# A change to a kernel

A Trainium2 kernel in raw Bass for eight cores. Each change is traced through the code before it is run; then its result is given, and at the end why.

## The inputs

From the reference program:

~~~python
kernel_name = 'mk_prb_d1_jaxref_1024_f0a4fb'
~~~

The reference program's inputs, by name, type and shape, before any split over the cores:

~~~text
L0_attn_x: float32 [2, 8192, 1024]
L0_attn_norm1_scale: float32 [1024]
L0_attn_norm2_scale: float32 [1024]
L0_attn_w_qkv: float32 [1024, 3072]
L0_attn_w_out: float32 [1024, 1024]
L0_attn_w_gate: float32 [1024, 1024]
L0_attn_b_gate: float32 [1024]
L0_attn_pos_bias: float32 [44, 16]
L0_attn_w_ffn_gate: float32 [1024, 2816]
L0_attn_w_ffn_up: float32 [1024, 2816]
L0_attn_w_ffn_down: float32 [2816, 1024]
L0_attn_offsets: int32 [44]
L0_ffn_w1_w: float32 [4096, 1024]
L0_ffn_w1_s: float32 [4096]
L0_ffn_w2_w: float32 [4096, 1024]
L0_ffn_w2_s: float32 [4096]
L0_ffn_h1_w: float32 [4096, 4096]
L0_ffn_h1_s: float32 [4096]
L0_ffn_h2_w: float32 [4096, 4096]
L0_ffn_h2_s: float32 [4096]
L0_ffn_w3_w: float32 [1024, 4096]
L0_ffn_w3_s: float32 [1024]
~~~

## The kernel

This version passes the check below. Parts that the changes do not touch are left out, as marked.

~~~python
from contextlib import ExitStack
import numpy as np
import ml_dtypes
import concourse.bass as bass
import concourse.mybir as mybir
from concourse.bass_utils import run_bass_kernel_spmd
F32 = mybir.dt.float32
BF16 = mybir.dt.bfloat16
AF = mybir.ActivationFunctionType
ALU = mybir.AluOpType
AX = mybir.AxisListType
BF = ml_dtypes.bfloat16
# ... lines 13 to 18 left out
QT_N = OWN // 128
# ... lines 20 to 38 left out
def _split(offsets):
    desc = sorted((int(o) for o in offsets), reverse=True)
    sparse = [o for o in desc if o > DENSE]
    return desc, sparse, [o for o in desc if o <= DENSE]
def build_nc(offsets):
# ... lines 44 to 51 left out
    def din(name, shape, dt=F32):
        return nc.dram_tensor(name, shape, dt, kind="ExternalInput")
    def dint(name, shape, dt):
        return nc.dram_tensor(name, shape, dt, kind="Internal")
# ... lines 56 to 69 left out
    out_t = nc.dram_tensor("out", [8, 128, OWN], F32, kind="ExternalOutput")
# ... lines 71 to 78 left out
    d_hid = [dint(f"d_hid{r}", [128, 16 * 2048], BF16) for r in range(2)]
    d_gtab = dint("d_gtab", [H, GL], F32)
    d_grep = dint("d_grep", [H, 128, GL], F32)
    ctx = ExitStack()
    def sem(name):
        return ctx.enter_context(nc.semaphore(name))
    def sb(stack, name, shape, dt):
        return stack.enter_context(nc.sbuf_tensor(name, shape, dt))
    def ps(stack, name, shape, dt=F32):
        return stack.enter_context(nc.psum_tensor(name, shape, dt))
    s_cst = sb(ctx, "s_cst", [128, C_N + 3], F32)
    s_ones = sb(ctx, "s_ones", [128, 128], BF16)
    s_id = sb(ctx, "s_id", [128, 128], BF16)
# ... lines 92 to 101 left out
    st0 = ExitStack()
# ... lines 103 to 125 left out
    st0.close()
    st1 = ExitStack()
# ... lines 128 to 147 left out
    s_P = sb(st1, "s_P", [128, 4 * 256], BF16)
    s_PT = sb(st1, "s_PT", [128, 8 * 128], BF16)
# ... lines 150 to 170 left out
    PT3 = s_PT[:, :].rearrange("p (c q) -> p c q", c=8)
# ... lines 172 to 176 left out
    st1.close()
    st2 = ExitStack()
    st3 = ExitStack()
# ... lines 180 to 183 left out
    s_R1 = sb(st3, "s_R1", [128, 32 * 1024], BF16)
# ... lines 185 to 188 left out
    s_rr = [sb(st3, f"s_rr{i}", [128, 512], F32) for i in range(2)]
    st3.close()
    st4 = ExitStack()
    s_rl = [sb(st4, f"s_rl{i}", [128, 1024], F32) for i in range(2)]
    s_ol = [sb(st4, f"s_ol{i}", [128, 1024], F32) for i in range(2)]
    s_os = [sb(st4, f"s_os{i}", [128, 1024], F32) for i in range(2)]
    s_gap = sb(st4, "s_gap", [128, 2048], F32)
    s_hatt = sb(st4, "s_hatt", [128, 22 * OWN], BF16)
    st4.close()
    st2.close()
    st5 = ExitStack()
    s_R0 = sb(st5, "s_R0", [128, 32 * 1024], BF16)
    st5.close()
    R = [s_R0, s_R1]
    hatt = s_hatt[:, :].rearrange("p (c t) -> p c t", c=22)
    xn23 = s_xn2[:, :].rearrange("p (c t) -> p c t", c=8)
    gT3 = [x[:, :].rearrange("p (c t) -> p c t", c=8) for x in s_gT]
    wo3 = s_wo[:, :].rearrange("p (k o) -> p k o", k=8)
    xnb3 = s_xnb[:, :].rearrange("p (c t) -> p c t", c=8)
    r13 = s_r1[:, :].rearrange("p (c t) -> p c t", c=8)
    rq3 = s_rq[:, :].rearrange("p (c t) -> p c t", c=8)
    sp0 = ExitStack()
    p_gm = [ps(sp0, f"p_gm{i}", [128, 512]) for i in range(4)]
    p_s1 = [ps(sp0, f"p_s1{i}", [128, 512]) for i in range(2)]
    p_s2 = [ps(sp0, f"p_s2{i}", [128, 512]) for i in range(2)]
    sp0.close()
    sp1 = ExitStack()
    p_f = [ps(sp1, f"p_f{i}", [128, 1024]) for i in range(2)]
    sp2 = ExitStack()
    p_S = ps(sp2, "p_S", [128, 1024])
# ... lines 219 to 224 stand in the diff
    pA, pB = p_f[0][:, 0:512], p_f[0][:, 512:1024]
    pXY = [p_f[1][:, 0:512], p_f[1][:, 512:1024]]
    q_cst, q_x, q_wm = sem("q_cst"), [sem(f"q_x{i}") for i in range(2)], [sem(f"q_wm{i}") for i in range(8)]
    q_bg, q_bsp = sem("q_bg"), sem("q_bsp")
    q_scat, q_gtab, q_grep = sem("q_scat"), sem("q_gtab"), sem("q_grep")
    q_xn = sem("q_xn")
    q_st = [sem(f"q_st{i}") for i in range(2)]
    q_b = [sem(f"q_b{i}") for i in range(9)]
    q_hs = [sem(f"q_hs{i}") for i in range(3)]
    q_xh = sem("q_xh")
# ... lines 235 to 241 stand in the diff
    q_gu = [sem(f"q_gu{i}") for i in range(2)]
    q_tab, q_gd, q_id = sem("q_tab"), sem("q_gd"), sem("q_id")
    q_xx = [sem(f"q_xx{i}") for i in range(2)]
    q_o1 = [sem(f"q_o1{i}") for i in range(2)]
    q_wo, q_gT, q_xnb, q_r1 = sem("q_wo"), [sem(f"q_gT{i}") for i in range(2)], sem("q_xnb"), sem("q_r1")
    q_fl = [sem(f"q_fl{i}") for i in range(2)]
    q_out = [sem(f"q_out{i}") for i in range(2)]
    t_stat, t_gm, t_f, t_h, t_p = sem("t_stat"), sem("t_gm"), sem("t_f"), sem("t_h"), sem("t_p")
    t_qk, t_av, t_o, t_sr = sem("t_qk"), sem("t_av"), sem("t_o"), sem("t_sr")
    t_tr, t_gt, t_pt = sem("t_tr"), sem("t_gt"), sem("t_pt")
    v_init, v_xb, v_var, v_apl, v_ga = sem("v_init"), sem("v_xb"), sem("v_var"), sem("v_apl"), sem("v_ga")
    v_f, v_e, v_s, v_t, v_p = sem("v_f"), sem("v_e"), sem("v_s"), sem("v_t"), sem("v_p")
    v_att, v_fix, v_fin = sem("v_att"), sem("v_fix"), sem("v_fin")
    v_r1, v_xn2, v_pre = sem("v_r1"), sem("v_xn2"), sem("v_pre")
    a_sq, a_m2, a_ln, a_ev, a_sig = sem("a_sq"), sem("a_m2"), sem("a_ln"), sem("a_ev"), sem("a_sig")
    a_f, a_h, a_p, a_psp, a_ex = sem("a_f"), sem("a_h"), sem("a_p"), sem("a_psp"), sem("a_ex")
    a_qk, a_gt, a_pt = sem("a_qk"), sem("a_gt"), sem("a_pt")
    a_rq, a_rr = sem("a_rq"), sem("a_rr")
    def own(b):
        return b >= HB
    apl_end = []
    n = 0
    for b in range(NB):
        n += 12 if own(b) else 10
        apl_end.append(n)
    gm_evac, gm_first = [], []
    na = nv = 0
    for b in range(NB):
        gm_first.append(len(gm_evac))
        for tt in range(4):
            for w in range(4 if own(b) else 2):
                for half in range(2):
                    if w < 3:
                        na += 1
                        gm_evac.append((a_ev, na))
                    else:
                        nv += 1
                        gm_evac.append((v_ga, nv))
    N_GM, N_EV, N_GA = len(gm_evac), na, nv
    def ev_before(b, tt):
        return 16 * min(b, HB) + 24 * max(0, b - HB) + (6 if own(b) else 4) * tt
    def ga_before(b, tt):
        return 8 * max(0, b - HB) + (2 * tt if own(b) else 0)
    NP = 64
    STEPS = []
    for r in range(2):
        STEPS += [("W", r, j) for j in range(16)] + [("H", r, i) for i in range(32)]
    first_point, n_points = [], 0
    for (kind, _, _) in STEPS:
        first_point.append(n_points)
        n_points += 0 if kind == "W" else 5
    NU = QT_N * 4
    base = [u * n_points // NU for u in range(NU)] + [n_points]
    att_v, att_t, att_a, att_s = {}, {}, {}, {}
# ... lines 296 to 324 stand in the diff
    sp_runs = _runs(sparse)
    def tg(r, oc, w):
        return 64 * r + 2 * oc + w + 1
    OFF = (0, 2)
    occ = [[] for _ in range(9)]
    landed = [0] * 9
    b_w12, free_w12, land_w12 = {}, {}, {}
    b_h, free_h, land_h = {}, {}, {}
    xh_blk, xh_free = [], []
    for r in range(2):
        x_blk = [(OFF[r] + 6 + n) % 9 for n in range(3)]
        xh_blk.append(x_blk)
        xh_free.append([occ[b] for b in x_blk])
        for b in x_blk:
            occ[b] = [(t_f, tg(r, 31, 1))]
        for oc in range(32):
            b = OFF[r] + oc % 6
            b_w12[r, oc], free_w12[r, oc] = b, occ[b]
            landed[b] += 16
            land_w12[r, oc] = (q_b[b], landed[b])
            occ[b] = [(t_f, tg(r, oc, 1))]
        for i in range(32):
            g = 32 * r + i
            gone = [("A11", [(t_h, 7 * g + 1), (v_s, 4 * g + 3)]), ("S1", [(t_h, 7 * g + 2), (v_s, 4 * g + 2)]),
                    ("S2", [(t_h, 7 * g + 3), (v_s, 4 * g + 4)]), ("A21", [(t_h, 7 * g + 4)]),
                    ("A22", [(t_h, 7 * g + 6)]), ("A12", [(t_h, 7 * g + 5), (v_s, 4 * g + 4)]),
                    ("S4", [(t_h, 7 * g + 7)])]
            for k, (what, free) in enumerate(gone):
                b = (OFF[r] + 7 * i + k) % 9
                b_h[g, what], free_h[g, what] = b, occ[b]
                if what[0] == "A":
                    landed[b] += 16
                    land_h[g, what] = (q_b[b], landed[b])
                occ[b] = free
    def a_out(g, what):
        last = g % 32 == 15
        return 5 * g + {"P1": 1, "C11": 2, "C22": 4 if last else 3, "C21": 3 if last else 4, "C12": 5}[what]
# ... lines 362 to 374 left out
    for hf in range(2):
        for oc in range(8):
            sched.append(("w3", hf, oc, n_slab + oc))
        n_slab += 8
    for th in range(2):
        for oc in range(22):
# ... lines 381 to 383 left out
    for oc in range(8):
# ... lines 385 to 389 left out
    for (kind, _, _, _) in sched:
        if kind == "fg":
# ... lines 392 to 396 left out
    G_of = {(k, f, oc): i for i, (k, f, oc, _) in enumerate(sched)}
# ... lines 398 to 400 left out
    def done(kind, f, oc):
        return evac[G_of[(kind, f, oc)]][1]
    def tensor_prog(t):
        def stats(b):
# ... lines 405 to 408 left out
                t.wait_ge(v_apl, apl_end[b - 2])
            t.wait_ge(v_xb, b + 1)
            for c in range(8):
                t.matmul(p_s1[p][:, :], s_ones[:, :], xb3[:, c, :], start=(c == 0), stop=(c == 7))
            t.wait_ge(a_sq, 4 * (b + 1))
            for c in range(8):
                mm = t.matmul(p_s2[p][:, :], s_ones[:, :], sq3[:, c, :], start=(c == 0), stop=(c == 7))
            mm.then_inc(t_stat, 1)
        def project(b):
            p = b & 1
            t.wait_ge(v_apl, apl_end[b])
            gi = gm_first[b]
            for tt in range(4):
                for w in range(4 if own(b) else 2):
                    for half in range(2):
                        if tt == 0 and b in (0, HB):
                            t.wait_ge(q_wm[2 * w + half], 16)
                        if gi >= 4:
                            t.wait_ge(*gm_evac[gi - 4])
                        for kc in range(8):
                            mm = t.matmul(p_gm[gi & 3][:, :], xa3[p][:, kc, tt * 128:(tt + 1) * 128],
                                          wm3[2 * w + half][:, kc, :], start=(kc == 0), stop=(kc == 7))
                        mm.then_inc(t_gm, 1)
                        gi += 1
        stats(0)
        for b in range(NB):
            if b + 1 < NB:
                stats(b + 1)
            project(b)
# ... lines 438 to 445 stand in the diff
            for k, m in enumerate((n, n - 1) if u % 16 == 0 else (n,)):
                t.wait_ge(q_kv[m & 3], 16 * (m // 4 + 1))
                for c in range(2):
                    c0 = 256 + k * 256 + c * 128
                    mm = t.transpose(p_T[:, c0:c0 + 128], s_kvt[m & 3][:, c * 128:(c + 1) * 128], s_id[:, :])
# ... lines 451 to 457 stand in the diff
        def scores(u):
# ... lines 459 to 465 stand in the diff
                    c0 = (h % 2) * 512 + ch * 256 + j * 128
                    mm = t.matmul(p_S[:, c0:c0 + 128], qT3[r0:r0 + 64, ch, :], kT3[(n - 1 + j) & 1][r0:r0 + 64, ch, :],
                                  start=True, stop=True, tile_position=(r0, 0))
# ... lines 469 to 479 stand in the diff
            t.wait_ge(a_pt, u + 1)
            if u:
                t.wait_ge(v_fin, 2 * (u - 1) + 1)
            for h in range(4):
                for j in range(2):
                    mm = t.matmul(p_av[:, h * 64:(h + 1) * 64], PT3[:, 2 * h + j, :],
# ... lines 486 to 503 stand in the diff
                if oc:
                    t.wait_ge(a_f, 32 * r + oc)
                elif r:
                    t.wait_ge(a_h, a_out(31, "C11"))
                    t.wait_ge(v_e, 5 * 31 + 4)
            elif oc:
                t.wait_ge(v_f, 2 * (32 * r + oc))
            elif r:
                t.wait_ge(v_e, 5 * 31 + 5)
            wt = blk[b_w12[r, oc]]
            for kc in range(8):
                xh = blk[xh_blk[r][kc // 2]] if kc < 6 else s_stB[:, :]
                for b in range(2):
                    c0 = (kc & 1) * 1024 + b * 512
                    mm = t.matmul(p_f[w][:, b * 512:(b + 1) * 512], wt[:, w * 1024 + kc * 128:w * 1024 + (kc + 1) * 128],
                                  xh[:, c0:c0 + 512], start=(kc == 0), stop=(kc == 7))
            mm.then_inc(t_f, 1)
        def product(g, bank, what, form, start=True):
            wt = blk[b_h[g, what]]
            r, i = g // 32, g % 32
            if i == 16:
                t.wait_ge(q_F[form], 16 * (r + 1))
            for j in range(16):
                if i == 0 and j >= 14:
                    if form == "B11":
                        t.wait_ge(v_f, 2 * (32 * r + 2 * j) + 1)
                    elif form[0] == "B":
                        t.wait_ge(v_f, 2 * (32 * r + 2 * j + 1) + (1 if form == "B21" else 2))
                    else:
# ... lines 533 to 538 left out
                mm = t.matmul(bank, wt[:, j * 128:(j + 1) * 128], s_F[form][:, j * 512:(j + 1) * 512],
                              start=(start and j == 0), stop=(j == 15), skip_group_check=not start)
            mm.then_inc(t_h, 1)
# ... lines 542 to 579 left out
        def out_proj(b):
            t.wait_ge(q_gT[b & 1], 16 * (b // 2 + 1))
            if b == 0:
                t.wait_ge(q_wo, 16)
                t.wait_ge(v_fin, 2 * NU)
                t.wait_ge(a_gt, NU)
            for oc in range(8):
                oi = b * 8 + oc
                if oi >= 2:
                    t.wait_ge(v_r1, oi - 1)
                for kc in range(8):
                    mm = t.matmul(p_o[oi & 1][:, :], wo3[:, kc, oc * 128:(oc + 1) * 128], gT3[b & 1][:, kc, :],
                                  start=(kc == 0), stop=(kc == 7))
                mm.then_inc(t_o, 1)
        def norm2(b):
            t.wait_ge(a_rq, b + 1)
            if b >= 2:
                t.wait_ge(a_rr, 2 * (b - 2) + 1)
            for c in range(8):
                mm = t.matmul(p_sr[b & 1][:, :], s_ones[:, :], rq3[:, c, :], start=(c == 0), stop=(c == 7))
            mm.then_inc(t_sr, 1)
        t.wait_ge(*gm_evac[N_GM - 3])
        t.wait_ge(a_ev, N_EV)
        t.wait_ge(v_ga, N_GA)
        t.wait_ge(q_id, 16)
        for s, (kind, r, i) in enumerate(STEPS):
            if kind == "W":
                if i == 0:
                    t.wait_ge(q_xh, 64 * (r + 1))
                for n in range(4):
# ... lines 610 to 617 stand in the diff
                t.wait_ge(a_h, a_out(NP - 1, "C11"))
                t.wait_ge(v_e, 5 * (NP - 1) + 4)
            elif G == 1:
                t.wait_ge(v_e, 5 * (NP - 1) + 5)
            else:
                t.wait_ge(*evac[G - 2])
            w = slab[(sl + 1) % 3]
# ... lines 625 to 635 stand in the diff
                    if kind == "w3":
                        at = (kc // 2) * 2048 + ((1, 0), (2, 3))[kc & 1][b] * 512
                        src = R[f][:, at:at + 512]
                    elif kind == "fd":
                        src = hatt[:, kc, f * 1024 + b * 512:f * 1024 + (b + 1) * 512]
                    else:
                        src = xn23[:, kc, f * 1024 + b * 512:f * 1024 + (b + 1) * 512]
# ... lines 643 to 648 stand in the diff
        v.memset(s_gpb[:, :], NEG).then_inc(v_init, 1)
        def cast(b):
            p = b & 1
            v.wait_ge(q_x[p], 16 * (b // 2 + 1))
            if b:
                v.wait_ge(t_stat, b)
            v.tensor_copy(s_xb[:, :], s_x32[p][:, :]).then_inc(v_xb, 1)
        def variance(b):
            v.wait_ge(t_stat, b + 1)
            v.wait_ge(a_m2, b + 1)
            if b:
                v.wait_ge(a_ln, 4 * b)
            v.tensor_sub(s_var[:, :], p_s2[b & 1][:, :], s_m2[:, :]).then_inc(v_var, 1)
            v.wait_ge(v_var, 2 * b + 1)
            v.tensor_scalar_max(s_var[:, :], s_var[:, :], 0.0).then_inc(v_var, 1)
        def center(b):
            p = b & 1
            for hh in range(2):
                cs = slice(4 * hh, 4 * hh + 4)
                v.tensor_sub(x323[p][:, cs, :], x323[p][:, cs, :],
                             p_s1[p][:, :].unsqueeze(1).broadcast_to((128, 4, 512))).then_inc(v_apl, 1)
        def scaled(b):
            p = b & 1
            n0 = apl_end[b - 1] if b else 0
            v.wait_ge(a_ln, 4 * (b + 1))
            if own(b):
                if b > HB:
                    v.wait_ge(q_xn, 16 * (b - HB))
                for hh in range(2):
                    cs = slice(4 * hh, 4 * hh + 4)
# ... lines 679 to 717 left out
        def prod(u):
# ... lines 719 to 724 left out
            v.tensor_mul(prod3, ksp3[i][:, :, 0:256],
                         s_qu[i][:, :].unsqueeze(1).broadcast_to((128, NSP, 256))).then_inc(v_att, 1)
        def sums(u):
            qt, h4 = u % 16, u // 16
            n0 = NV * u
            v.wait_ge(v_att, n0 + 1)
            v.tensor_reduce(s_ssp[:, :], s_prod[:, :].rearrange("p (n d) -> p n d", d=64),
                            axis=AX.X, op=ALU.add).then_inc(v_att, 1)
            v.wait_ge(v_att, n0 + 2)
            v.tensor_add(ssp3, ssp3, bsp3[:, :, 4 * h4:4 * h4 + 4]).then_inc(v_att, 1)
            v.wait_ge(v_att, n0 + 3)
            v.tensor_add(ssp3, ssp3, mask3[:, qt, :].unsqueeze(2).broadcast_to((128, NSP, 4))).then_inc(v_att, 1)
        def soft(u):
            n0 = NV * u
# ... lines 739 to 742 left out
            v.tensor_tensor(s_scr[:, :].rearrange("p (c b k) -> p c b k", c=2, b=2),
                            p_S[:, :].rearrange("p (b c k) -> p c b k", b=2, c=2),
                            s_tab[:, :].rearrange("p (c b k) -> p c b k", c=2, b=2), ALU.add).then_inc(v_att, 1)
            v.wait_ge(v_att, n0 + 5)
# ... lines 747 to 749 left out
            v.tensor_reduce(s_mb[:, :], scr3, axis=AX.X, op=ALU.max).then_inc(v_att, 1)
            v.wait_ge(v_att, n0 + 4)
            v.tensor_reduce(s_ms[:, :], s_ssp[:, :].rearrange("p (o h) -> p h o", o=NSP),
                            axis=AX.X, op=ALU.max).then_inc(v_att, 1)
            v.wait_ge(v_att, n0 + 7)
            v.tensor_max(s_mm[:, :], s_mb[:, :], s_ms[:, :]).then_inc(v_att, 1)
            v.wait_ge(v_att, n0 + 8)
            v.tensor_scalar_mul(s_nm[:, :], s_mm[:, :], -1.0).then_inc(v_att, 1)
            v.tensor_sub(ss23, ssp3, s_mm[:, :].unsqueeze(1).broadcast_to((128, NSP, 4))).then_inc(v_att, 1)
        def weigh(u):
            i = u & 1
            v.wait_ge(a_psp, u + 1)
            v.tensor_mul(prod4, ksp3[i][:, :, 256:512].rearrange("p o (h d) -> p o h d", h=4),
                         psp3.unsqueeze(3).broadcast_to((128, NSP, 4, 64))).then_inc(v_att, 1)
            v.tensor_reduce(s_ds[:, :], s_psp[:, :].rearrange("p (o h) -> p h o", o=NSP),
                            axis=AX.X, op=ALU.add).then_inc(v_att, 1)
        def total(u):
            n0 = NV * u
            v.wait_ge(v_att, n0 + 11)
            v.tensor_reduce(s_acc[:, :], s_prod[:, :].rearrange("p (o e) -> p e o", o=NSP),
                            axis=AX.X, op=ALU.add).then_inc(v_att, 1)
            v.wait_ge(a_ex, 4 * (u + 1))
            v.wait_ge(v_att, n0 + 12)
            v.tensor_add(s_dn[:, :], s_db[:, :], s_ds[:, :]).then_inc(v_att, 1)
            v.wait_ge(v_att, n0 + 14)
            v.reciprocal(s_rd[:, :], s_dn[:, :]).then_inc(v_att, 1)
            v.wait_ge(v_att, n0 + 15)
            v.wait_ge(q_gu[u & 1], 16 * (u // 2 + 1))
            v.tensor_mul(s_gr[:, :].rearrange("p (h d) -> p h d", h=4),
                         s_gu[u & 1][:, :].rearrange("p (h d) -> p h d", h=4),
                         s_rd[:, :].unsqueeze(2).broadcast_to((128, 4, 64))).then_inc(v_att, 1)
        def close(u):
            v.wait_ge(t_av, u + 1)
            v.wait_ge(v_att, NV * (u + 1))
            v.tensor_add(s_acc[:, :], p_av[:, 0:256], s_acc[:, :]).then_inc(v_fin, 1)
            if u:
                v.wait_ge(q_gd, 16 * u)
            v.wait_ge(v_fin, 2 * u + 1)
            v.tensor_mul(s_gd[:, :], s_acc[:, :], s_gr[:, :]).then_inc(v_fin, 1)
        def attend(point):
            for (what, u) in att_v.get(point, ()):
                if what == "prod":
                    prod(u)
                elif what == "sums":
                    sums(u)
                elif what == "soft":
                    soft(u)
                elif what == "weigh":
                    weigh(u)
                elif what == "total":
                    total(u)
                else:
                    close(u)
# ... lines 803 to 825 left out
        def forms_h(g):
            i = g % 32
            v.wait_ge(a_h, a_out(g, "C12"))
            if i < 15:
                if i:
                    v.wait_ge(q_spB, spB[g - 1])
                elif g:
# ... lines 833 to 911 left out
        for s, (kind, r, i) in enumerate(STEPS):
            if kind == "W":
# ... lines 914 to 920 left out
        close(NU - 1)
        n_w3 = n_fd = 0
        for G, (kind, f, oc, sl) in enumerate(sched):
            if kind == "w3":
                i = n_w3 & 1
                v.wait_ge(t_p, G + 1)
# ... lines 927 to 929 left out
                v.scalar_tensor_tensor(s_oo[i][:, :], p_f[G & 1][:, :], cst(C_S3 + oc), s_xx[i][:, :],
# ... lines 931 to 934 left out
            elif kind == "fu":
                v.wait_ge(t_p, G + 1)
                v.wait_ge(a_p, done("fg", f, oc))
                hv = hatt[:, oc, f * 1024:(f + 1) * 1024]
                v.tensor_mul(hv, hv, p_f[G & 1][:, :]).then_inc(v_p, 1)
            elif kind == "fd":
                i = n_fd & 1
                preadd(n_fd)
                v.wait_ge(t_p, G + 1)
# ... lines 944 to 946 left out
                v.tensor_add(s_os[i][:, :], p_f[G & 1][:, :], s_rl[i][:, :]).then_inc(v_p, 1)
                n_fd += 1
    def scalar_prog(a):
# ... lines 950 to 974 left out
        def evacuate(b, tt):
# ... lines 976 to 981 left out
            for w in range(3 if own(b) else 2):
                for half in range(2):
                    a.wait_ge(t_gm, gi + 1)
                    if w < 2:
                        a.activation(kv4[i][:, 2 * half:2 * half + 2, w, :],
                                     p_gm[gi & 3][:, :].rearrange("p (g e) -> p g e", g=2),
                                     AF.Copy).then_inc(a_ev, 1)
                    else:
                        a.activation(s_qs[i][:, half * 512:(half + 1) * 512], p_gm[gi & 3][:, :],
                                     AF.Copy, scale=0.125).then_inc(a_ev, 1)
# ... lines 992 to 1007 left out
                    square(b + 1, 0, 2)
                evacuate(b - 1, 1)
                if b + 1 < NB:
                    square(b + 1, 2, 4)
                evacuate(b - 1, 2)
                evacuate(b - 1, 3)
        for tt in range(4):
            evacuate(NB - 1, tt)
        def exps(u):
            a.wait_ge(v_att, NV * u + 10)
            a.activation(s_psp[:, :], s_ss2[:, :], AF.Exp).then_inc(a_psp, 1)
            if u:
                a.wait_ge(t_pt, u)
            for h in range(4):
                hs = slice(h * 256, (h + 1) * 256)
                a.activation(s_P[:, hs], s_scr[:, hs], AF.Exp, bias=s_nm[:, h:h + 1],
                             accum_out=s_db[:, h:h + 1]).then_inc(a_ex, 1)
        def qkcopy(u):
            n = u + u // 16 + 1
            a.wait_ge(t_tr, u + 1)
            if u:
                a.wait_ge(t_qk, u)
            a.activation(s_qT[:, :], p_T[:, 0:256], AF.Copy).then_inc(a_qk, 1)
            a.activation(s_kT[n & 1][:, :], p_T[:, 256:512], AF.Copy).then_inc(a_qk, 1)
            if u % 16 == 0:
                a.activation(s_kT[(n - 1) & 1][:, :], p_T[:, 512:768], AF.Copy).then_inc(a_qk, 1)
        def gcopy(u):
            a.wait_ge(t_gt, u + 1)
            a.activation(s_gd[:, :], p_T[:, 768:1024], AF.Copy).then_inc(a_gt, 1)
        def ptcopy(u):
# ... lines 1038 to 1044 stand in the diff
                    qkcopy(u)
                elif what == "exps":
                    exps(u)
                elif what == "ptcopy":
                    ptcopy(u)
                else:
                    gcopy(u)
        def silu(r, oc):
            a.wait_ge(t_f, tg(r, oc, 0))
            n = 32 * r + oc
            if r and oc == 0:
                a.wait_ge(a_h, 5 * 32)
            if oc >= 2:
                a.wait_ge(v_f, 2 * (n - 1))
            a.activation(si[oc & 1], p_f[0][:, :], AF.Silu, scale=cst(C_S1 + oc)).then_inc(a_f, 1)
        def hidden(g, what, src):
            r, i = g // 32, g % 32
            col = (C_H1 if i < 16 else C_H2) + 2 * (i % 16) + (what[1] == "2")
            if what == "C12":
                dst = tA["G12"]
            elif i == 15:
                dst = s_F["B" + what[1:]][:, 15 * 512:16 * 512]
            else:
                dst = tA["B" + what[1:]]
            a.activation(dst, src, AF.Gelu, scale=cst(col)).then_inc(a_h, 1)
        def late(g):
            a.wait_ge(v_e, 5 * g + 5)
            hidden(g, "C12", t1)
        def pair(g, s):
            r, i = g // 32, g % 32
# ... lines 1075 to 1081 left out
            else:
                a.wait_ge(a_h, a_out(g - 1, "C12"))
            a.activation(t1, pA, AF.Copy).then_inc(a_h, 1)
            attend(p0 + 1)
            attend(p0 + 2)
            a.wait_ge(t_h, 7 * g + 5)
            if i:
                a.wait_ge(q_spA, spA[g - 1])
                if i <= 16:
                    a.wait_ge(v_t, n_t(g - 1) + 4)
            elif g:
                a.wait_ge(q_spA, spA[g - 1])
            hidden(g, "C11", pA)
            attend(p0 + 3)
            if i == 15:
                a.wait_ge(v_e, 5 * g + 4)
                hidden(g, "C21", t2)
                a.wait_ge(t_h, 7 * g + 7)
                hidden(g, "C22", t3)
            else:
                a.wait_ge(v_e, 5 * g + 3)
                hidden(g, "C22", t3)
                a.wait_ge(v_e, 5 * g + 4)
                hidden(g, "C21", t2)
            attend(p0 + 4)
            if i == 31:
                late(g)
        for s, (kind, r, i) in enumerate(STEPS):
            if kind == "W":
                silu(r, 2 * i)
# ... lines 1112 to 1118 stand in the diff
                a.wait_ge(v_r1, 8 * (b + 1))
                if b:
                    a.wait_ge(t_sr, b)
                a.activation(s_rq[:, :], s_r1[:, :], AF.Square).then_inc(a_rq, 1)
            elif kind == "w3" and f == 1:
                b = oc // 2
                a.wait_ge(t_sr, b + 1)
                if b >= 2:
                    a.wait_ge(v_xn2, 8 * (b - 1))
                a.activation(s_rr[b & 1][:, :], p_sr[b & 1][:, :], AF.Ln, bias=cst(C_CV + 2)).then_inc(a_rr, 1)
                a.wait_ge(a_rr, 2 * b + 1)
                a.activation(s_rr[b & 1][:, :], s_rr[b & 1][:, :], AF.Exp, scale=-0.5).then_inc(a_rr, 1)
            elif kind == "fg":
                if f == 0 and oc == 0:
                    a.wait_ge(q_o1[0], 16 * 8)
                    a.wait_ge(q_o1[1], 16 * 8)
                a.wait_ge(t_p, G + 1)
                a.activation(hatt[:, oc, f * 1024:(f + 1) * 1024], p_f[G & 1][:, :], AF.Silu).then_inc(a_p, 1)
    tiles = [(b, tt) for b in range(NB) for tt in range(4)]
    def store_count(k):
        return 16 * sum(3 if own(tiles[j][0]) else 1 for j in range(k & 1, k + 1, 2))
    def gpsimd_prog(g):
        for i in range(8):
            g.dma_start(s_wm[i][:, :], wm_in.ap()[i]).then_inc(q_wm[i], 16)
        def up(r, oc):
            for (q, val) in free_w12[r, oc]:
                g.wait_ge(q, val)
            b = b_w12[r, oc]
            g.dma_start(blk[b], w12_in.ap()[oc]).then_inc(q_b[b], 16)
        def quarter(n, what):
            for (q, val) in free_h[n, what]:
                g.wait_ge(q, val)
            b = b_h[n, what]
            m = n % 32
            g.dma_start(blk[b], hq_in[m // 16].ap()[m % 16][QUARTER[what]]).then_inc(q_b[b], 16)
        for r in range(2):
            for oc in range(32):
                up(r, oc)
            for n in range(32 * r, 32 * r + 32):
                for what in ("A11", "A21", "A22", "A12") if n % 32 else ("A21", "A22", "A12", "A11"):
                    quarter(n, what)
        srcs = [(w3_in, i) for i in range(8)] * 2 + [(wf_in, i) for i in range(11)] * 2 + [(wd_in, i) for i in range(8)]
        for sl, (src, i) in enumerate(srcs):
            k = (sl + 1) % 3
            if sl >= 3:
                g.wait_ge(t_p, slab_last[sl - 3] + 1)
            else:
                for (q, val) in occ[2 * k] + occ[2 * k + 1]:
# ... lines 1167 to 1173 stand in the diff
    def sync_prog(s):
        def load_x(b):
            p = b & 1
            if b >= 2:
                s.wait_ge(v_apl, apl_end[b - 2])
                s.wait_ge(a_sq, 4 * (b - 1))
            s.dma_start(x323[p], x_in.ap()[b]).then_inc(q_x[p], 16)
        load_x(0)
        s.dma_start(s_cst[:, 0:C_N], cst_in.ap()).then_inc(q_cst, 16)
        s.dma_start(s_ones[:, :], ones_in.ap()).then_inc(q_cst, 16)
        load_x(1)
        s.wait_ge(v_init, 1)
        i0 = len(desc) - len(dense)
        for (i, step, cnt) in _runs(dense):
            at = 255 - dense[i]
            dst = s_gpb[:, at:at - step * cnt:-step] if cnt > 1 else s_gpb[:, at:at + 1]
            s.dma_start(dst, posb_in.ap()[:, i0 + i:i0 + i + cnt], allow_slow_non_contiguous=True).then_inc(q_scat, 16)
        s.wait_ge(q_scat, 16 * len(_runs(dense)))
        s.dma_start(d_gtab.ap(), s_gpb[:, :]).then_inc(q_gtab, 16)
        s.dma_start(s_bg[:, :], bass.AP(bg_in, 0, [[0, 128], [1, D]])).then_inc(q_bg, 16)
        s.dma_start(s_bsp[:, :], bass.AP(posf_in, 0, [[0, 128], [1, NSP * H]])).then_inc(q_bsp, 16)
        def store_tile(k):
            b, tt = tiles[k]
            i = k & 1
            r = (b * 4 + tt) * 128
            s.wait_ge(a_ev, ev_before(b, tt) + (6 if own(b) else 4))
            s.dma_start(d_kv.ap()[r:r + 128, :], s_kv[i][:, :]).then_inc(q_st[i], 16)
            if own(b):
                s.dma_start(d_q.ap()[r - HALO:r - HALO + 128, :], s_qs[i][:, :]).then_inc(q_st[i], 16)
                s.wait_ge(a_sig, ga_before(b, tt) + 2)
# ... lines 1204 to 1236 left out
        def load(u):
# ... lines 1238 to 1240 left out
            if u >= 2:
                s.wait_ge(v_att, NV * (u - 2) + 16)
# ... lines 1243 to 1248 left out
        def kvload(u):
# ... lines 1250 to 1255 left out
        def table(h4):
            if h4:
                s.wait_ge(v_att, NV * (16 * h4 - 1) + 5)
            s.dma_start(tab3, bass.AP(d_grep, 4 * h4 * 128 * GL + 127,
                                      [[GL - 1, 128], [128 * GL, 4], [1, 256]])).then_inc(q_tab, 16)
        def store(u):
            qt, h4 = u % 16, u // 16
            s.wait_ge(a_gt, u + 1)
            s.dma_start(d_gT.ap().rearrange("c p t -> p c t")[:, 2 * h4:2 * h4 + 2, qt * 128:(qt + 1) * 128],
                        s_gd[:, :].rearrange("p (c t) -> p c t", c=2)).then_inc(q_gd, 16)
        def attend(point):
            for (what, u) in att_s.get(point, ()):
                if what == "load":
                    load(u)
                elif what == "kvload":
                    kvload(u)
                elif what == "table":
                    table(u)
                else:
                    store(u)
        def spill(g):
# ... lines 1277 to 1283 left out
            elif i > 15:
                s.wait_ge(a_h, a_out(g, "C12"))
                s.dma_start(d_hid[r].ap()[:, (i - 16) * 2048:(i - 15) * 2048], s_stA[:, :]).then_inc(q_spA, 16)
# ... lines 1287 to 1295 left out
        def reload_h0(k):
            s.wait_ge(t_h, 7 * (NP - 1) + k + 1)
            s.dma_start(s_R0[:, k * 8192:(k + 1) * 8192], d_hid[0].ap()[:, k * 8192:(k + 1) * 8192]).then_inc(q_R0[k], 16)
# ... lines 1299 to 1302 left out
        s.dma_start(s_id[:, :], ident_in.ap()).then_inc(q_id, 16)
        table(0)
        load(0)
        kvload(0)
        load(1)
        for st, (kind, r, i) in enumerate(STEPS):
            p0 = first_point[st]
            n = 32 * r + i
            if kind == "W":
                if i == 0 and r:
                    spill(31)
            else:
                attend(p0)
                if i:
                    spill(n - 1)
                if i == 16:
                    reload(r, 5)
                    reload(r, 6)
                attend(p0 + 1)
                if i == 15:
                    reload(r, 0)
                elif n == NP - 1:
                    reload_h0(0)
                elif i == 31:
                    load_half(1)
                attend(p0 + 2)
                if i == 15:
                    reload(r, 1)
                    reload(r, 2)
                elif n == NP - 1:
                    reload_h0(1)
                    reload_h0(2)
                attend(p0 + 3)
                if i == 15:
                    reload(r, 3)
                elif n == NP - 1:
                    reload_h0(3)
                attend(p0 + 4)
# ... lines 1341 to 1347 stand in the diff
                i = k & 1
                if k >= 2:
                    s.wait_ge(v_p, done("w3", (k - 2) // 8, (k - 2) % 8))
# ... lines 1351 to 1360 stand in the diff
                    load_xnb(0)
                if oc >= 1:
                    store_o1(k - 1)
                if hf == 1 and oc & 1:
                    b = oc // 2
                    s.wait_ge(v_r1, 8 * (b + 1))
                    s.dma_start(d_r1.ap().rearrange("c p t -> p c t")[:, :, b * 512:(b + 1) * 512], r13).then_inc(q_r1, 16)
                    if b < 3:
                        load_xnb(b + 1)
                        if b + 2 < 4:
                            load_gT(b + 2)
            store_o1(hf * 8 + 7)
        def store_o1(k):
# ... lines 1374 to 1379 stand in the diff
            s.dma_start(xnb3, d_xn.ap().rearrange("c p t -> p c t")[:, :, b * 512:(b + 1) * 512]).then_inc(q_xnb, 16)
        def load_gT(b):
            if b >= 2:
                s.wait_ge(t_o, 8 * (b - 1))
            s.dma_start(gT3[b & 1], d_gT.ap().rearrange("c p t -> p c t")[:, :, b * 512:(b + 1) * 512]).then_inc(q_gT[b & 1], 16)
        s.wait_ge(t_h, 7 * NP)
        s.wait_ge(a_h, 5 * NP)
        s.wait_ge(v_att, NV * NU)
        s.wait_ge(t_av, NU)
        last_matrix(0)
        last_matrix(1)
        s.wait_ge(q_r1, 16 * 4)
        s.wait_ge(q_o1[0], 16 * 8)
        s.wait_ge(q_o1[1], 16 * 8)
        s.wait_ge(v_xn2, 32)
        s.wait_ge(t_sr, 4)
        for k in range(16):
            oc, th = k // 2, k % 2
            i = k & 1
            ts = slice(th * 1024, (th + 1) * 1024)
            if k >= 2:
                s.wait_ge(v_p, done("fd", (k - 2) % 2, (k - 2) // 2))
            s.dma_start(s_rl[i][:, :], d_r1.ap()[oc][:, ts]).then_inc(q_fl[i], 16)
            s.dma_start(s_ol[i][:, :], d_o1.ap()[oc][:, ts]).then_inc(q_fl[i], 16)
            if k >= 2:
                kk = k - 2
                s.dma_start(out_t.ap()[kk // 2][:, (kk % 2) * 1024:(kk % 2 + 1) * 1024], s_os[i][:, :]).then_inc(q_out[i], 16)
        for kk in (14, 15):
            s.wait_ge(v_p, done("fd", kk % 2, kk // 2))
# ... lines 1409 to 1417 left out
    ctx.close()
    return nc
_NC_CACHE = {}
def kernel(**inputs):
    x = np.asarray(inputs["L0_attn_x"], dtype=np.float32)
    offsets = np.asarray(inputs["L0_attn_offsets"]).astype(np.int64)
    order = np.argsort(-offsets, kind="stable")
# ... lines 1425 to 1495 left out
~~~

## The check

Each version is built for the chip and then run in the instruction-level simulator with its race detector on. The run must end, and the outputs must be finite and agree with the reference within bounds. A version can fail by a data race, a semaphore race, a deadlock, NaN or inf, wrong values, a read of memory that it has not written, or a refusal by the build. The simulator fills memory that was never written with NaN and refuses most reads of bytes that still belong to an earlier tile.

## Change 1, to the kernel above

~~~diff
--- before.py
+++ after.py
@@ -219,6 +219,9 @@
     p_av = ps(sp2, "p_av", [128, 512])
     p_T = ps(sp2, "p_T", [128, 1024], BF16)
     sp2.close()
+    sp3 = ExitStack()
+    p_PT = ps(sp3, "p_PT", [128, 1024], BF16)
+    sp3.close()
     p_o = [ps(sp1, f"p_o{i}", [128, 512]) for i in range(2)]
     p_sr = [ps(sp1, f"p_sr{i}", [128, 512]) for i in range(2)]
     sp1.close()
@@ -235,7 +238,7 @@
     q_spA, q_spB = sem("q_spA"), sem("q_spB")
     q_F = {f: sem(f"q_F{f}") for f in FORMS}
     q_R0 = [sem(f"q_R0{i}") for i in range(4)]
-    q_R1 = sem("q_R1")
+    q_R1 = [sem(f"q_R1{i}") for i in range(4)]
     q_ksp = [sem(f"q_ksp{i}") for i in range(2)]
     q_qu = [sem(f"q_qu{i}") for i in range(2)]
     q_kv = [sem(f"q_kv{i}") for i in range(4)]
@@ -296,29 +299,30 @@
     def put(table, point, what, u):
         table.setdefault(point, []).append((what, u))
     for u in range(NU):
-        if u:
-            put(att_v, base[u], "close", u - 1)
-            put(att_t, base[u], "values", u - 1)
-            put(att_t, base[u] + 3, "gT", u - 1)
-            put(att_a, base[u] + 3, "gcopy", u - 1)
-            put(att_s, base[u] + 4, "store", u - 1)
-        put(att_v, base[u], "prod", u)
         put(att_t, base[u], "qkT", u)
         put(att_a, base[u], "qkcopy", u)
         put(att_t, base[u] + 1, "scores", u)
+        put(att_v, base[u], "prod", u)
         put(att_v, base[u] + 1, "sums", u)
-        if u + 1 < NU:
-            put(att_s, base[u] + 2, "kvload", u + 1)
         put(att_v, base[u] + 2, "soft", u)
         put(att_a, base[u] + 2, "exps", u)
         put(att_v, base[u] + 4, "weigh", u)
-        put(att_t, base[u] + 4, "PT", u)
-        put(att_a, base[u] + 4, "ptcopy", u)
         put(att_v, min(base[u] + 5, n_points - 1), "total", u)
+        put(att_t, base[u] + 5, "PT", u)
+        put(att_a, base[u] + 5, "ptcopy", u)
+        put(att_t, base[u] + 7, "values", u)
+        put(att_v, base[u] + 8, "close", u)
+        put(att_t, base[u] + 9, "gT", u)
+        put(att_a, base[u] + 9, "gcopy", u)
+        put(att_s, base[u] + 11, "store", u)
+        if u + 1 < NU:
+            put(att_s, base[u] + 3, "kvload", u + 1)
         if u + 2 < NU:
             put(att_s, base[u] + 6, "load", u + 2)
         if u % 16 == 15 and u + 1 < NU:
             put(att_s, base[u] + 4, "table", u // 16 + 1)
+    def after(table):
+        return [e for point in sorted(table) if point >= n_points for e in table[point]]
     def n_qk(u):
         return 2 * u + (u + 15) // 16
     NV = 16
@@ -438,8 +442,9 @@
         def qkT(u):
             n = u + u // 16 + 1
             if u:
-                t.wait_ge(a_pt, u)
                 t.wait_ge(a_qk, n_qk(u))
+            if u >= 2:
+                t.wait_ge(a_gt, u - 1)
             t.wait_ge(q_qu[u & 1], 16 * (u // 2 + 1))
             for c in range(2):
                 t.transpose(p_T[:, c * 128:(c + 1) * 128], s_qu[u & 1][:, c * 128:(c + 1) * 128], s_id[:, :])
@@ -451,7 +456,9 @@
             mm.then_inc(t_tr, 1)
         def gT(u):
             t.wait_ge(v_fin, 2 * (u + 1))
-            t.wait_ge(a_pt, u + 1)
+            t.wait_ge(a_qk, n_qk(min(u + 2, NU)))
+            if u:
+                t.wait_ge(a_gt, u)
             for c in range(2):
                 mm = t.transpose(p_T[:, 768 + c * 128:768 + (c + 1) * 128], s_gd[:, c * 128:(c + 1) * 128], s_id[:, :])
             mm.then_inc(t_gt, 1)
@@ -459,7 +466,7 @@
             n = u + u // 16 + 1
             t.wait_ge(a_qk, n_qk(u + 1))
             if u:
-                t.wait_ge(v_att, NV * (u - 1) + 5)
+                t.wait_ge(a_pt, u)
             for h in range(4):
                 r0, ch = (h % 2) * 64, h // 2
                 for j in range(2):
@@ -469,11 +476,9 @@
             mm.then_inc(t_qk, 1)
         def PT(u):
             t.wait_ge(a_ex, 4 * (u + 1))
-            t.wait_ge(a_qk, n_qk(u + 1))
-            if u:
-                t.wait_ge(a_gt, u)
+            t.wait_ge(v_att, NV * u + 5)
             for c in range(8):
-                mm = t.transpose(p_T[:, c * 128:(c + 1) * 128], s_P[:, c * 128:(c + 1) * 128], s_id[:, :])
+                mm = t.transpose(p_PT[:, c * 128:(c + 1) * 128], s_P[:, c * 128:(c + 1) * 128], s_id[:, :])
             mm.then_inc(t_pt, 1)
         def values(u):
             n = u + u // 16 + 1
@@ -486,18 +491,20 @@
                                   s_kvt[(n - 1 + j) & 3][:, 256 + h * 64:256 + (h + 1) * 64],
                                   start=(h == 0 and j == 0), stop=(h == 3 and j == 1))
             mm.then_inc(t_av, 1)
+        def piece(what, u):
+            if what == "qkT":
+                qkT(u)
+            elif what == "scores":
+                scores(u)
+            elif what == "PT":
+                PT(u)
+            elif what == "values":
+                values(u)
+            else:
+                gT(u)
         def attend(point):
             for (what, u) in att_t.get(point, ()):
-                if what == "qkT":
-                    qkT(u)
-                elif what == "scores":
-                    scores(u)
-                elif what == "PT":
-                    PT(u)
-                elif what == "values":
-                    values(u)
-                else:
-                    gT(u)
+                piece(what, u)
         def up(r, oc, w):
             if w == 0:
                 t.wait_ge(*land_w12[r, oc])
@@ -610,8 +617,7 @@
                     up(r, 2 * i + n // 2, n & 1)
             else:
                 pair(32 * r + i, s)
-        values(NU - 1)
-        gT(NU - 1)
+        rest_t = after(att_t)
         for G, (kind, f, oc, sl) in enumerate(sched):
             t.wait_ge(q_hs[(sl + 1) % 3], 16 * (sl // 3 + 1))
             if G == 0:
@@ -625,11 +631,11 @@
             n_kc, w0 = {"w3": (32, 0), "fg": (8, (oc & 1) * 2048), "fu": (8, (oc & 1) * 2048 + 1024), "fd": (22, 0)}[kind]
             if kind == "fg" and oc == 0:
                 t.wait_ge(v_xn2, 16 * (f + 1))
-            if kind == "w3" and f == 1 and oc == 0:
-                t.wait_ge(q_R1, 16)
             for kc in range(n_kc):
                 if kind == "w3" and f == 0 and oc == 0 and kc % 8 == 0:
                     t.wait_ge(q_R0[kc // 8], 16)
+                if kind == "w3" and f == 1 and oc == 0 and kc % 8 == 0:
+                    t.wait_ge(q_R1[kc // 8], 16)
                 if oc == 0 and kind == "fd" and kc in (0, 21):
                     t.wait_ge(v_p, done("fu", f, 20 if kc == 0 else 21))
                 for b in range(2):
@@ -643,6 +649,8 @@
                     mm = t.matmul(p_f[G & 1][:, b * 512:(b + 1) * 512], w[:, w0 + kc * 128:w0 + (kc + 1) * 128], src,
                                   start=(kc == 0), stop=(kc == n_kc - 1))
             mm.then_inc(t_p, 1)
+            if G < len(rest_t):
+                piece(*rest_t[G])
             if kind == "w3" and f == 1:
                 (norm2 if oc & 1 else out_proj)(oc // 2)
     def vector_prog(v):
@@ -1038,7 +1046,7 @@
             a.wait_ge(t_pt, u + 1)
             if u:
                 a.wait_ge(t_av, u)
-            a.activation(s_PT[:, :], p_T[:, :], AF.Copy).then_inc(a_pt, 1)
+            a.activation(s_PT[:, :], p_PT[:, :], AF.Copy).then_inc(a_pt, 1)
         def attend(point):
             for (what, u) in att_a.get(point, ()):
                 if what == "qkcopy":
@@ -1112,7 +1120,11 @@
                 silu(r, 2 * i + 1)
             else:
                 pair(32 * r + i, s)
-        gcopy(NU - 1)
+        for (what, u) in after(att_a):
+            if what == "ptcopy":
+                ptcopy(u)
+            else:
+                gcopy(u)
         for G, (kind, f, oc, sl) in enumerate(sched):
             if kind == "w3" and f == 1 and oc % 2 == 0:
                 b = oc // 2
@@ -1167,7 +1179,7 @@
                     g.wait_ge(q, val)
             n = 22 * 128 if src is wd_in else 4096
             g.dma_start(slab[k][:, 0:n], src.ap()[i]).then_inc(q_hs[k], 16)
-            if sl == 4:
+            if sl == 5:
                 g.wait_ge(v_fin, 2 * NU)
                 g.wait_ge(q_gd, 16 * NU)
                 g.dma_start(s_wo[:, :], wout_in.ap()).then_inc(q_wo, 16)
@@ -1341,7 +1353,8 @@
                 if i == 15:
                     reload(r, 4)
         spill(NP - 1)
-        store(NU - 1)
+        for (_, u) in after(att_s)[:-1]:
+            store(u)
         def last_matrix(hf):
             for oc in range(8):
                 k = hf * 8 + oc
@@ -1351,10 +1364,16 @@
                 src = x_in.ap().rearrange("b p c t -> p c b t")[:, oc, HB + 2 * hf:HB + 2 * hf + 2, :]
                 s.dma_start(s_xx[i][:, :].rearrange("p (b t) -> p b t", b=2), src).then_inc(q_xx[i], 16)
                 if k == 0:
+                    s.wait_ge(a_gt, NU)
+                    store(NU - 1)
+                if k == 1:
                     s.wait_ge(q_spA, spA[NP - 1])
-                    s.dma_start(s_R1[:, :], d_hid[1].ap()).then_inc(q_R1, 16)
+                if 1 <= k < 5:
+                    load_R1(k - 1)
+                if k == 5:
                     s.wait_ge(q_gd, 16 * NU)
                     load_gT(0)
+                if k == 6:
                     load_gT(1)
                 if k == 8:
                     s.wait_ge(t_p, 8)
@@ -1374,6 +1393,8 @@
             hf, oc = k // 8, k % 8
             s.wait_ge(v_p, done("w3", hf, oc))
             s.dma_start(d_o1.ap()[oc][:, hf * 1024:(hf + 1) * 1024], s_oo[k & 1][:, :]).then_inc(q_o1[k & 1], 16)
+        def load_R1(k):
+            s.dma_start(s_R1[:, k * 8192:(k + 1) * 8192], d_hid[1].ap()[:, k * 8192:(k + 1) * 8192]).then_inc(q_R1[k], 16)
         def load_xnb(b):
             if b:
                 s.wait_ge(v_r1, 8 * b)
~~~

### Trace

1. The hunks in order:
   - PSUM: `p_PT` is allocated after `sp2.close()`.
   - `q_R1` becomes four semaphores.
   - The point table is re-spaced; `after` collects the points past the end.
   - `qkT`, `gT`, `scores` and `PT` get other waits, and PT writes `p_PT`.
   - `piece` replaces the if-chain.
   - The tail `values`/`gT` become `rest_t`, played after matrix groups G=0, 1, 2.
   - The R1 waits go per quarter.
   - `ptcopy` reads `p_PT`; the scalar tail plays `after(att_a)`.
   - The `s_wo` load moves to `sl == 5`.
   - The sync tail plays store(62) early and store(63) inside `last_matrix`; R1 is loaded in quarters at k=1..4, and `load_gT` moves to k=5 and 6.

2. Banks. `p_f` holds 2×4 KiB, four banks. `p_S` is 4 KiB (banks 4, 5), `p_av` is bank 6, and `p_T` at 1024 bf16 is bank 7. After `sp2.close()`, `p_PT` at 2 KiB takes bank 4, the first half of `p_S`; `p_o` and `p_sr` then reuse banks 4 to 7. No space overflow follows. Every hazard is now `p_S` against `p_PT`.

3. Can PT(u) overwrite scores still being read? `soft` reads `p_S` in its `tensor_tensor`. On vector, prod is increment 1, sums are 2 to 4, and this read is 5. PT waits `v_att, NV*u+5`, so the read is finished. Can scores(u+1) overwrite a `p_PT` still being copied? It waits `a_pt, u+1`, the increment of ptcopy(u). The removed `v_att` wait in scores is implied, because ptcopy(u) waits `t_pt`, which follows PT's `v_att` wait. The Trainium skill's PSUM page makes any two engines in one bank × quadrant a collision; both directions are fenced here. Each scores matmul has `start=True, stop=True`, so the bits PT leaves behind do no harm. The final `p_o` writer in bank 4 waits `a_gt, NU` and `v_fin, 2*NU`, which come after ptcopy(63). Closed.

4. Schedule numbers: 64 pairs of 5 points, n_points=320, NU=64, base[u]=5u.
   - Tensor: PT(u-1), qkT(u) at 5u; scores(u) at 5u+1; values(u-1) at 5u+2; gT(u-1) at 5u+4.
   - Scalar: ptcopy(u-1), qkcopy(u) at 5u; exps(u) at 5u+2; gcopy(u-1) at 5u+4.
   - Vector: total(u-1), prod(u), sums(u), soft(u), close(u-1) at 5u+3, weigh(u).
   - Sync: store(u-2), load(u+1) at 5u+1; kvload(u+1) at 5u+3.

5. `p_T` bank 7. qkT(u) writes columns 0:768 and must follow qkcopy(u-1) (`a_qk, n_qk(u)`) and gcopy(u-2) (`a_gt, u-1`). gT(u-2) at 5u-1 is the last gT before it, so the count is right. gT(u) runs after qkT(u+1) and waits `n_qk(u+2)`, all copies through unit u+1. For u=0 that is n_qk(2)=4+1=5: three copies of unit 0 and two of unit 1. For u=63 the min gives n_qk(64). It also waits gcopy(u-1). No PE write meets an ACT read in this bank.

6. `p_av` and `s_acc`. values(u) waits `v_fin, 2*(u-1)+1`, close(u-1)'s read of `p_av`. close(u-1) now follows soft(u) but still precedes total(u), which rewrites `s_acc` and `s_gr`. Order of increments on `v_att` is unchanged, because close uses `v_fin`. close(u) waits `q_gd, 16*u`; store(u-1) sits at 5u+6, before close at 5u+8.

7. kvload. At unit 15 two tiles are loaded; the tile at n(15)-2 is last read by values(14), at point 77, and kvload(16) stands at 78. The waits inside kvload are left out; values moved by two points and kvload by one, so kvload(16) still stands after values(14).

8. Are all points visited? Tensor uses +2 and vector +3 for the first time. Their pair code is left out. The scalar and sync pairs call all five points, including scalar's +1, at which neither table puts anything. That favours five calls, without proving it. Likewise gT(u-1) on tensor at +4 needs close at vector's +3 in the same pair; where these fall among the hidden products is not printed.

9. Tail. Points of 320 and above: PT(63) at 320, values(63) at 322, gT(63) at 324; ptcopy and gcopy likewise; store(62) at 321 and store(63) at 326; total(63) is clamped to 319, after weigh. close(63) at 323 is issued by the retained `close(NU - 1)`. `after(att_s)[:-1]` is store(62) alone, so each store happens once.

10. Does the tail deadlock? G=0 and G=1 need only slabs, R0 and `a_h`/`v_e`. PT(63) follows G=0, values(63) G=1. This lets close(63) run; its `q_gd, 16*63` needs store(62), issued before `last_matrix`. Sync's `t_av, NU` is then met, and it issues `s_xx` for k=0 before waiting `a_gt, NU`. Vector evacuates G=0, tensor does G=2, then gT(63), gcopy(63), and sync stores unit 63. GpSimd at `sl == 5` waits for `q_gd, 16*NU` only after slab 5 is issued, itself after `t_p` 3. At `sl == 4` the stall would stand before slab 5; here it is later and is met. No cycle.

11. R1 quarters. Quarter k is columns k*8192; the matmul's `at` for kc 0 to 7 lies in 0..8191, so `q_R1[kc // 8]` matches. Each semaphore receives 16 once. `q_spA` is waited at k=1 before the first quarter; later quarters follow in the same stream. R1 also comes after `a_gt, NU`, as before. `load_R1` is defined before `last_matrix` is called.

12. Weakened order: formerly store(63), with its `a_gt, NU`, preceded all of `last_matrix`. Now `s_xx[0]` at k=0 is loaded after `v_att, NV*NU` and `t_av, NU` only. Could it overlay `s_acc`, `s_gr` or `s_gd`, still used by close(63) and gT(63)? For `s_acc`, `s_gr` and `s_gd` the allocation lines are left out. Vector's own `s_oo` writes come after close(63) on its queue.

13. The riskiest new access is PT into bank 4, closed by `t.wait_ge(v_att, NV * u + 5)` and by `t.wait_ge(a_pt, u)` in scores. What stays open is the `s_xx[0]` overlay and the hidden pair order of step 8; neither shows a fault in print. The forecast is that the version passes, with a data race as the next likeliest result.

Verdict before the run: it passes the check (chance of passing: 77 in 100).

### Result

The version passed the check. It also gave the right result on a Trainium2 chip.

## Why change 1 passed

A near version failed with a data race:

~~~text
PsumBankConflict: PSUM bank conflict (core 0): PE WRITE(p_T) and the earlier Activation READ(p_T) both use PSUM bank 7, partitions 0-31, and nothing orders them: the earlier instruction is Activation instruction #297 and engine PE is only synchronized with Activation instructions through #293.
Prior Instruction I-25027 : ACT Activation out=[dt.bfloat16@s_gd_set:[[256, 128], [1, 256]]] in=[dt.bfloat16@p_T_set+768:[[1024, 128], [1, 256]], 0, 1, 0] func=ActivationFunctionType.Copy  update:S[a_gt]++1
[cut]
~~~

From that version to this one:

~~~diff
--- before.py
+++ after.py
@@ -444,4 +444,6 @@
             if u:
                 t.wait_ge(a_qk, n_qk(u))
+            if u >= 2:
+                t.wait_ge(a_gt, u - 1)
             t.wait_ge(q_qu[u & 1], 16 * (u // 2 + 1))
             for c in range(2):
@@ -455,4 +457,5 @@
         def gT(u):
             t.wait_ge(v_fin, 2 * (u + 1))
+            t.wait_ge(a_qk, n_qk(min(u + 2, NU)))
             if u:
                 t.wait_ge(a_gt, u)
~~~

The easiest break was in `p_T`, PSUM bank 7. `gT(u-2)` now stands at point 5u-1, just before `qkT(u)` at 5u, and `gcopy(u-2)` still has to read the bank. `qkT(u)`'s own wait `a_qk, n_qk(u)` reaches only `qkcopy(u-1)`. `PT(u-1)`'s `a_ex` wait reaches `exps(u-1)`, which precedes `gcopy(u-2)` on the Activation queue. What orders the pair is `t.wait_ge(a_gt, u - 1)`: u-1 increments are `gcopy(0)` to `gcopy(u-2)`.

The near version lacks that line. Its message names `p_T`, bank 7 and Activation #297, the read `p_T_set+768` that updates `a_gt`, so `gcopy`. The writing call is not named, but only `qkT` and `gT` write `p_T`, and `gT` already has `t.wait_ge(a_gt, u)` in the near version, so it is `qkT`. In an ordinary pair four instructions run from the last `exps` to `gcopy`: C11, C22, C21, `gcopy`. That fits #293 to #297 (likely).

The columns are disjoint (0:512 or 0:768 against 768:1024). The deciding rule, from the message and the Trainium skill's PSUM page, is per bank and quadrant.

The new bank-4 sharing is kept by `t.wait_ge(v_att, NV * u + 5)` in `PT` and `t.wait_ge(a_pt, u)` in `scores`.

The trace in hindsight. The forecast was right. Step 5 decided it, closing bank 7 with the `a_gt, u-1` count that the near version lacks; step 13 instead ranked bank 4 as riskiest.

Step 5, "qkT(u) writes columns 0:768": that holds only where u % 16 == 0; otherwise 0:512. Step 12, "after `v_att, NV*NU` and `t_av, NU` only": `t_h, 7 * NP` and `a_h, 5 * NP` are waited there too. Step 2, "Every hazard is now `p_S` against `p_PT`", is false: the transposes in `p_T`, bank 7, are a hazard too, as step 5 treats it and the near version shows. None of these changes the outcome.

Steps 7, 8 and 12 rested partly on left-out lines: the kvload waits, the pair order and the buffer overlays. The pass settles these doubts for the check, and the right result on the chip shows no harm there.

To carry over. When a schedule is re-spaced and waits of transposes that shared one PSUM bank are removed, recount for each PE write the last Activation read of that bank and find the wait that reaches it, even where the columns are disjoint.
